# Rescheduling the last three sequences' routing and row scatters, and the expert-table steps, around the start of the expert-tile loop

A Trainium2 kernel in raw Bass, reviewed for correctness before it was run.

## The reference

~~~python
import numpy as np
import jax
import jax.numpy as jnp
def _softmax(x, axis=-1):
    return jax.nn.softmax(x, axis=axis)
def _gelu(x):
    return jax.nn.gelu(x, approximate=True)
def _silu(x):
    return jax.nn.silu(x)
def _sigmoid(x):
    return jax.nn.sigmoid(x)
def _layernorm(x, axis=-1, eps=1e-05):
    m = jnp.mean(x, axis=axis, keepdims=True)
    v = jnp.var(x, axis=axis, keepdims=True)
    return (x - m) / jnp.sqrt(v + eps)
def _scatter_add(tgt, idx, src, axis=0):
    return tgt.at[idx].add(src)
def _segment_sum(src, seg, n):
    return jax.ops.segment_sum(src, seg, n)
kernel_name = 'mk_seq_postln_d1_jaxref_r8_889007'
def setup_inputs(seed: int=0):
    np.random.seed(seed)
    _w = jnp.asarray
    def _L0_attn_setup():
        import jax, jax.numpy as jnp
        import numpy as np
        D_MODEL = 128
        N_HEADS = 16
        LAMBDA = 0.5
        EPS = 1e-09
        key = jax.random.key(seed)
        ks = jax.random.split(key, 5)
        B, L, D = (2, 256, D_MODEL)
        scale = 1.0 / np.sqrt(D)
        return {'x': jax.random.normal(ks[0], (B, L, D), dtype=jnp.float32), 'Wq': jax.random.normal(ks[1], (D, D), dtype=jnp.float32) * scale, 'bq': jnp.zeros((D,), dtype=jnp.float32), 'Wk': jax.random.normal(ks[2], (D, D), dtype=jnp.float32) * scale, 'bk': jnp.zeros((D,), dtype=jnp.float32), 'Wv': jax.random.normal(ks[3], (D, D), dtype=jnp.float32) * scale, 'bv': jnp.zeros((D,), dtype=jnp.float32), 'Wo': jax.random.normal(ks[4], (D, D), dtype=jnp.float32) * scale, 'bo': jnp.zeros((D,), dtype=jnp.float32)}
    _L0_attn_in = _L0_attn_setup()
    def _L0_ffn_setup():
        import jax, jax.numpy as jnp
        import numpy as np
        JITTER_EPS = 0.01
        def phi_routing(logits, jitter_eps=JITTER_EPS):
            m, sel = jax.lax.top_k(logits, 2)
            T, E = logits.shape
            m1 = m[:, :1]
            factor1 = jnp.maximum(jnp.abs(logits), m1)
            mask1 = (m1 - logits) / factor1 > 2.0 * jitter_eps
            p1 = jax.nn.softmax(jnp.where(mask1, -jnp.inf, logits), axis=-1)
            mult1 = jnp.take_along_axis(p1, sel[:, :1], axis=-1)
            m2 = m[:, 1:2]
            factor2 = jnp.maximum(jnp.abs(logits), m2)
            mask2 = (m2 - logits) / factor2 > 2.0 * jitter_eps
            drop_top1 = jnp.arange(E)[None, :] == sel[:, :1]
            p2 = jax.nn.softmax(jnp.where(mask2 | drop_top1, -jnp.inf, logits), axis=-1)
            mult2 = jnp.take_along_axis(p2, sel[:, 1:2], axis=-1)
            return (jnp.concatenate([mult1, mult2], axis=-1), sel)
        key = jax.random.key(seed)
        k = jax.random.split(key, 5)
        B, S, H, F, E = (1, 64, 128, 512, 8)
        return {'hidden_states': jax.random.normal(k[0], (B, S, H), jnp.float32), 'gate_w': jax.random.normal(k[1], (E, H), jnp.float32) * 0.02, 'w1': jax.random.normal(k[2], (E, F, H), jnp.float32) * 0.02, 'w2': jax.random.normal(k[3], (E, H, F), jnp.float32) * 0.02, 'w3': jax.random.normal(k[4], (E, F, H), jnp.float32) * 0.02}
    _L0_ffn_in = _L0_ffn_setup()
    _d = {'L0_attn_x': _L0_attn_in['x'], 'L0_attn_Wq': _L0_attn_in['Wq'], 'L0_attn_bq': _L0_attn_in['bq'], 'L0_attn_Wk': _L0_attn_in['Wk'], 'L0_attn_bk': _L0_attn_in['bk'], 'L0_attn_Wv': _L0_attn_in['Wv'], 'L0_attn_bv': _L0_attn_in['bv'], 'L0_attn_Wo': _L0_attn_in['Wo'], 'L0_attn_bo': _L0_attn_in['bo'], 'L0_ffn_gate_w': _L0_ffn_in['gate_w'], 'L0_ffn_w1': _L0_ffn_in['w1'], 'L0_ffn_w2': _L0_ffn_in['w2'], 'L0_ffn_w3': _L0_ffn_in['w3']}
    _x0 = _d['L0_attn_x']
    _d['L0_attn_x'] = jax.random.normal(jax.random.fold_in(jax.random.key(seed), 1), (16, 512, 128), dtype=_x0.dtype)
    del _x0
    return _d
def reference(L0_attn_x, L0_attn_Wq, L0_attn_bq, L0_attn_Wk, L0_attn_bk, L0_attn_Wv, L0_attn_bv, L0_attn_Wo, L0_attn_bo, L0_ffn_gate_w, L0_ffn_w1, L0_ffn_w2, L0_ffn_w3):
    def _L0_attn_ref(x, Wq, bq, Wk, bk, Wv, bv, Wo, bo):
        import jax, jax.numpy as jnp
        import numpy as np
        D_MODEL = 128
        N_HEADS = 16
        LAMBDA = 0.5
        EPS = 1e-09
        B, L, D = x.shape
        H = N_HEADS
        dk = D // H
        def heads(y):
            return y.reshape(B, L, H, dk).transpose(0, 2, 1, 3)
        Q = heads(x @ Wq.T + bq)
        K = heads(x @ Wk.T + bk)
        V = heads(x @ Wv.T + bv)
        scores = jnp.einsum('bhqd,bhkd->bhqk', Q, K) / jnp.sqrt(jnp.float32(dk))
        probs = jax.nn.softmax(scores, axis=-1)
        intervened = probs.at[:, :, :, 0].set(0.0)
        denom = jnp.clip(intervened.sum(axis=-1, keepdims=True), 1e-09, None)
        intervened = intervened / denom
        combined = probs + LAMBDA * (intervened - probs)
        attn_out = jnp.einsum('bhqk,bhkd->bhqd', combined, V)
        attn_out = attn_out.transpose(0, 2, 1, 3).reshape(B, L, D)
        return attn_out @ Wo.T + bo
    def _L0_ffn_ref(hidden_states, gate_w, w1, w2, w3):
        import jax, jax.numpy as jnp
        import numpy as np
        JITTER_EPS = 0.01
        def phi_routing(logits, jitter_eps=JITTER_EPS):
            m, sel = jax.lax.top_k(logits, 2)
            T, E = logits.shape
            m1 = m[:, :1]
            factor1 = jnp.maximum(jnp.abs(logits), m1)
            mask1 = (m1 - logits) / factor1 > 2.0 * jitter_eps
            p1 = jax.nn.softmax(jnp.where(mask1, -jnp.inf, logits), axis=-1)
            mult1 = jnp.take_along_axis(p1, sel[:, :1], axis=-1)
            m2 = m[:, 1:2]
            factor2 = jnp.maximum(jnp.abs(logits), m2)
            mask2 = (m2 - logits) / factor2 > 2.0 * jitter_eps
            drop_top1 = jnp.arange(E)[None, :] == sel[:, :1]
            p2 = jax.nn.softmax(jnp.where(mask2 | drop_top1, -jnp.inf, logits), axis=-1)
            mult2 = jnp.take_along_axis(p2, sel[:, 1:2], axis=-1)
            return (jnp.concatenate([mult1, mult2], axis=-1), sel)
        B, S, H = hidden_states.shape
        E = w1.shape[0]
        x = hidden_states.reshape(-1, H)
        logits = x @ gate_w.T
        routing_weights, selected = phi_routing(logits)
        T = x.shape[0]
        wte = jnp.zeros((T, E), x.dtype).at[jnp.arange(T)[:, None], selected].add(routing_weights)
        out = jnp.zeros_like(x)
        for e in range(E):
            h = jax.nn.silu(x @ w1[e].T) * (x @ w3[e].T)
            out = out + wte[:, e:e + 1] * (h @ w2[e].T)
        return out.reshape(B, S, H)
    x = L0_attn_x
    x = _layernorm(x + _L0_attn_ref(x, L0_attn_Wq, L0_attn_bq, L0_attn_Wk, L0_attn_bk, L0_attn_Wv, L0_attn_bv, L0_attn_Wo, L0_attn_bo), axis=-1)
    x = _layernorm(x + _L0_ffn_ref(x, L0_ffn_gate_w, L0_ffn_w1, L0_ffn_w2, L0_ffn_w3), axis=-1)
    return x
_drawn_inputs = setup_inputs
def setup_inputs(seed=0):
    import zlib
    import numpy as np
    out = dict(_drawn_inputs(seed))
    spreads = {'L0_attn_bq': (0.0, 0.756),
     'L0_attn_bk': (0.0, 0.8),
     'L0_attn_bv': (0.0, 0.1),
     'L0_attn_bo': (0.0, 0.1)}
    factors = {'L0_ffn_gate_w': 3.968, 'L0_ffn_w1': 3.481, 'L0_ffn_w2': 3.463, 'L0_ffn_w3': 3.464}
    for name, (base, spread) in spreads.items():
        noise = np.random.default_rng([zlib.crc32(name.encode()), seed]).standard_normal(out[name].shape)
        drawn = base * np.exp(spread * noise) if base else spread * noise
        out[name] = jnp.asarray(drawn.astype(out[name].dtype))
    for name, factor in factors.items():
        out[name] = (out[name] * factor).astype(out[name].dtype)
    return out
~~~

## The kernel before

This version passed the check below.

Parts that the change does not touch are left out, as marked.

~~~python
from contextlib import ExitStack
import numpy as np
import concourse.bass as bass
from concourse import mybir
P = 128
NB, L, D = 16, 512, 128
NH = 16
DK = D // NH
NT = NB * L
QC = L // P
HG = 4
NG = NH // HG
VW = 32
PARTS = 3
KR = PARTS * PARTS * DK
MR = 2
E, F = 8, 512
FC = F // P
HALVES = 2
TK = HALVES * P
REGION = NT + TK
FULL = 2 * NT // TK - (E - 1)
TILES = FULL + (2 * NT - FULL * TK) // P + E - 1
ROUTED = NB - 3
FIRST = 2 * ROUTED * L // TK - (E - 1)
ROW = 132
SKIP = 1 << 20
EPS = 1e-5
JITTER2 = 0.02
SCALE = float(1.0 / np.sqrt(np.float32(DK)))
BIG = 3.0e38
def layer(nc, xT, x, wqT, wkT, wvT, woT, bq, bk, bv, bo, gateT, w1T, w3T, w2T, out):
    f32, bf16, i32 = mybir.dt.float32, mybir.dt.bfloat16, mybir.dt.int32
    ALU, ACT, AXX = mybir.AluOpType, mybir.ActivationFunctionType, mybir.AxisListType.X
    parts_d = nc.dram_tensor("parts_d", [2, 2, PARTS, DK, NH * L], bf16).ap()
    x1_d = nc.dram_tensor("x1_d", [NT, D], f32).ap()
    y_d = nc.dram_tensor("y_d", [NT, D], f32).ap()
    rows_d = nc.dram_tensor("rows_d", [E * REGION + E * TK, ROW], f32).ap()
# ... lines 39 to 43 left out
    with ctx:
        def sb(name, shape, dt=f32):
            return ctx.enter_context(nc.sbuf_tensor(name + "_sb", shape, dt))
        def sem(name):
            return ctx.enter_context(nc.semaphore(name))
        regions = [sb(f"region{n}", [P, E * F]) for n in range(4)]
        QS = [regions[n][:, :].bitcast(bf16).rearrange("p (h q) -> p h q", h=NH) for n in (0, 1)]
        KS = [regions[n][:, :].bitcast(bf16).rearrange("p (h q) -> p h q", h=NH) for n in (2, 3)]
        W1, W3, W2 = regions[0], regions[2], regions[1]
        pt_flat = [sb(f"probs{n}", [P, HG * QC * L]) for n in range(2)]
        PT = [t[:, :].rearrange("p (j c q) -> p j c q", j=HG, c=QC) for t in pt_flat]
# ... lines 55 to 66 left out
        VE = [sb(f"values{n}", [P, QC, NH, VW]) for n in range(2)]
# ... lines 68 to 71 left out
        TN = sb("TN", [P, NG, L // VW, VW])
# ... lines 73 to 83 left out
        LL = sb("logits", [P, 2, QC, E])
# ... lines 85 to 89 left out
        H = sb("H", [P, 2, QC, E])
# ... lines 91 to 102 left out
        XE = [sb(f"sent{n}", [P, QC, 2, ROW]) for n in range(2)]
# ... lines 104 to 115 left out
        def psum(name, banks):
            return ctx.enter_context(nc.psum_tensor(name, [P, banks, L], f32))
# ... lines 118 to 122 left out
        RING, YRING = 6, 3
        values_flat = VE[0][:, :, :, :].rearrange("p c h v -> p (c h v)")
        XG = [values_flat[:, n * HALVES * ROW:(n + 1) * HALVES * ROW].rearrange("p (w r) -> p w r", w=HALVES)
              for n in range(RING)]
        parts_flat = [t[:, :, :].rearrange("p t q -> p (t q)").bitcast(f32) for t in qk_parts]
        XGT = [parts_flat[1][:, n * TK:(n + 1) * TK] for n in range(2)]
        at = 0
        SG = [carve(0, at + n * FC * TK, FC * TK).rearrange("p (c q) -> p c q", c=FC) for n in range(2)]
        at += 2 * FC * TK
        HH = [carve(0, at + n * FC * TK, FC * TK).rearrange("p (c q) -> p c q", c=FC) for n in range(2)]
        at += 2 * FC * TK
        YO = [carve(0, at + n * TK, TK).rearrange("p (w d) -> p w d", w=HALVES) for n in range(YRING)]
# ... lines 135 to 140 left out
        FRING = 5
# ... lines 142 to 165 left out
        s_rt, s_expd, s_offs = sem("route_step"), sem("expd_done"), sem("offsets_step")
        s_sent_step, s_scattered = sem("sent_x"), sem("scattered")
        s_tab, s_tab_done = sem("table_step"), sem("table_done")
        s_ends, s_pad = sem("expert_ends"), sem("padding_stored")
# ... lines 170 to 180 left out
        UNITS, STEPS = NB * NG, 2 * QC
        PERIODS = range(-3 * NG, NB * NG)
# ... lines 183 to 186 left out
        BEHIND = {(0, 5): ("px", -2), (1, 3): ("v", 1), (2, 2): ("wo", -1),
                  (3, 1): ("q", 3), (3, 4): ("xt", -1), (3, 5): ("k", 3), (3, 6): ("gl", -1)}
        ROUTE = {(0, 1): 0, (0, 2): 1, (0, 3): 2, (0, 4): 3, (1, 1): 4, (1, 6): 5}
# ... lines 190 to 204 left out
        TAIL_RING = {(1, 1): ("px", NB - 2), (3, 0): ("wo", NB - 1), (5, 1): ("xt", NB - 1),
                     (6, 0): ("gl", NB - 1), (8, 1): ("px", NB - 1)}
        TAIL = ring_count
# ... lines 208 to 218 left out
        def halves(t):
            return HALVES if t < FULL else 1
        def rows_in(t):
            return s_xg[t % RING], 16 * (t // RING + 1)
        def rows_out(t):
# ... lines 224 to 226 left out
        SPARE, SENT = 16, 16 * 2 * QC
        NORM, LN, RT, SENT_STEPS, OFFS = 6, 2 * QC, 20, 4, QC + 1
        block = ctx.enter_context(nc.Block())
        @block.sync
        def _(sp):
# ... lines 232 to 244 left out
            sp.dma_start(bo_sb[:, :], bo.to_broadcast([P, D])).then_inc(s_weights, 16)
            def load_x(b):
                if is_seq(b - 1):
                    sp.wait_ge(s_ysum, b)
                sp.dma_start(x_sb[:, :, :], x_b[b]).then_inc(s_x, 16)
            def store_parts(b, which):
                sp.wait_ge(*split_done(b, which))
                if is_seq(b - 2):
                    for g in range(NG):
                        sp.wait_ge(*qk_loaded(NG * (b - 2) + g))
                sp.dma_start(parts_d[b % 2, which].rearrange("t d (h q) -> (d h) t q", q=L),
                             qk_parts[which][:, :, :]).then_inc(s_parts_stored[which], 16)
            def load_qk(u):
                b, g = divmod(u, NG)
                if g == 0:
                    sp.wait_ge(s_parts_stored[0], 16 * (b + 1))
                    sp.wait_ge(s_parts_stored[1], 16 * (b + 1))
                if is_unit(u - 2 * NG):
                    sp.wait_ge(s_ring_ready, ring_at["st", u - 2 * NG, 15] + 1)
                else:
                    sp.wait_ge(s_ones, b % 2 + 1)
                heads = slice(HG * g * L, HG * (g + 1) * L)
                stored_q, stored_k = (parts_d[b % 2, which][:, :, heads] for which in range(2))
                s_loaded = qk_loaded(u)[0]
                for a in range(PARTS):
                    rows = slice(PARTS * DK * a, PARTS * DK * (a + 1))
                    sp.dma_start(QS[b % 2][rows, HG * g:HG * (g + 1), :],
                                 stored_q[a].unsqueeze(1).to_broadcast([DK, PARTS, HG * L])).then_inc(s_loaded, 16)
                    sp.dma_start(KS[b % 2][rows, HG * g:HG * (g + 1), :],
                                 stored_k.rearrange("t d q -> d t q")).then_inc(s_loaded, 16)
            def move_negmax(u):
                b, g = divmod(u, NG)
                sp.wait_ge(s_m_split, u + 1)
                for t in range(MR):
                    sp.dma_start(QS[b % 2][KR + t:KR + t + 1, HG * g:HG * (g + 1), :]
                                 .rearrange("o h (c q) -> o (h c) q", c=QC),
                                 negmax_parts[u % 2][:, t, :]).then_inc(s_m_loaded[u % 2], 16)
            def zero_y(b):
                sp.dma_start(y_b[b], padrow[:, 0:D].unsqueeze(1).to_broadcast([P, QC, D])).then_inc(s_zeroed, 16)
            def store_x1(b):
                sp.wait_ge(s_xn, b + 1)
                sp.dma_start(x1_b[b], xn[:, :, :]).then_inc(s_x1_stored, 16)
            def load_weights(u, s_loaded, *weights):
                sp.wait_ge(s_ring_ready, ring_at["st", u, 15] + 1)
                words = slice(E * F // NG * (u % NG), E * F // NG * (u % NG + 1))
                for dst, src in weights:
                    sp.dma_start(dst[:, words], src[:, words]).then_inc(s_loaded, 16)
            for p in PERIODS:
                b, g = divmod(p, NG)
                if is_unit(p + 1):
                    move_negmax(p + 1)
                if g == 0 and is_seq(b - 1):
                    load_x(b - 1)
                if g == 1 and is_seq(b + 2):
                    store_parts(b + 2, 0)
                if g == 2:
                    if is_seq(b + 2):
                        store_parts(b + 2, 1)
                    if 0 < b + 3 < NB:
                        load_xT(b + 3)
                if is_unit(p + 6):
                    load_qk(p + 6)
                if g == 3:
                    if is_seq(b - 1):
                        store_x1(b - 1)
                        if b == 1:
                            sp.wait_ge(s_const, 1)
                        zero_y(b - 1)
                if UNITS - 2 * NG < p <= UNITS - NG:
                    load_weights(p - 1, s_w13, (W1, w1T), (W3, w3T))
                elif p > UNITS - NG:
                    load_weights(p - 1, s_w2, (W2, w2T))
            def pad_ends():
                sp.wait_ge(s_ends, 1)
                for e in range(E):
                    end = sp.value_load(end_i[0:1, e:e + 1], min_val=0, max_val=E * REGION - TK)
                    sp.dma_start(rows_d[bass.ds(end, TK), :].rearrange("(w p) r -> p w r", w=HALVES),
                                 padrow[:, :].unsqueeze(1).to_broadcast([P, HALVES, ROW])).then_inc(s_pad, 16)
            load_x(NB - 1)
            sp.wait_ge(s_scattered, SPARE + SENT * ROUTED)
            sp.wait_ge(s_tab_done, 1)
            sp.wait_ge(s_pv_ready, UNITS - NG)
            for t in range(TILES):
                if t == RING:
                    load_weights(UNITS - 1, s_w2, (W2, w2T))
                elif t == RING + 5:
                    store_x1(NB - 1)
                    zero_y(NB - 1)
                elif t == RING + 16:
                    pad_ends()
                elif t == FIRST:
                    sp.wait_ge(s_scattered, SPARE + SENT * NB)
                    sp.wait_ge(s_pad, 16 * E)
                    sp.wait_ge(s_tab_done, 3)
                if t >= RING:
                    sp.wait_ge(*rows_out(t - RING))
                row = sp.value_load(row0_i[0:1, t:t + 1], min_val=0, max_val=E * REGION + (E - 1) * TK)
                sp.dma_start(XG[t % RING][:, 0:halves(t), :], rows_d[bass.ds(row, P * halves(t)), :]
                             .rearrange("(w p) r -> p w r", p=P)).then_inc(s_xg[t % RING], 16)
            for t in range(TILES - YRING, TILES):
                sp.wait_ge(*rows_out(t))
            sp.wait_ge(s_pv_ready, UNITS)
            def final_load(b):
                if b >= FRING:
                    sp.wait_ge(s_f_sum, b - FRING + 1)
                sp.dma_start(X1[b % FRING], x1_f[b]).then_inc(s_f_in[b % FRING], 16)
                sp.dma_start(Y0[b % FRING], y_f[b]).then_inc(s_f_in[b % FRING], 16)
            def final_store(b):
                sp.wait_ge(s_f_norm, b + 1)
                sp.dma_start(out_f[b], RES[b % FRING]).then_inc(s_f_stored[b % FRING], 16)
            for b in range(FRING):
                final_load(b)
            for b in range(NB):
                if b + FRING < NB:
                    final_load(b + FRING)
                final_store(b)
            for b in range(NB - FRING, NB):
                sp.wait_ge(s_f_stored[b % FRING], 16 * (b // FRING + 1))
        @block.tensor
        def _(pe):
            def ring_bank(*what):
                n = ring_at[what]
                if n >= 3:
                    pe.wait_ge(s_ring_done, n - 2 if n < TAIL else n)
                return bank_of(n)
            def maxima(u, k):
                b, g = divmod(u, NG)
                n = STEPS * u + k
                if n >= 2:
                    pe.wait_ge(s_mx_done, n - 1)
                if k == 0:
                    pe.wait_ge(*qk_loaded(u))
                h = HG * g + k // 2
                for i in range(2):
                    c = 2 * (k % 2) + i
                    last = nc.tensor.matmul(mx_ps[n % 2][:, i, :], QS[b % 2][0:KR, h, P * c:P * (c + 1)],
                                            KS[b % 2][0:KR, h, :], start=True, stop=True)
                last.then_inc(s_mx_ready, 1)
            def scores(u, i):
                b, g = divmod(u, NG)
                h, c = HG * g + i // QC, i % QC
                bank = ring_bank("st", u, i)
                if i == 0:
                    pe.wait_ge(s_m_loaded[u % 2], 16 * MR * (u // 2 + 1))
                nc.tensor.matmul(bank, KS[b % 2][0:KR + MR, h, P * c:P * (c + 1)],
                                 QS[b % 2][0:KR + MR, h, :], start=True, stop=True).then_inc(s_ring_ready, 1)
            def values(u, c):
                b, g = divmod(u, NG)
                if c == 0:
                    if u > 0:
                        pe.wait_ge(s_acc_drained, u)
                    pe.wait_ge(s_ring_done, ring_at["st", u, 15] + 1)
                    pe.wait_ge(s_v_step, 3 * (b + 1))
                for j in range(HG):
                    last = nc.tensor.matmul(acc_ps[VW * j:VW * (j + 1), 0, :], VE[b % 2][:, c, HG * g + j, :],
                                            PT[u % 2][:, j, c, :], start=(c == 0), stop=(c == QC - 1))
                if c == QC - 1:
                    last.then_inc(s_pv_ready, 1)
            def negmax_to_rows(u):
# ... lines 404 to 461 left out
            def tile_in(t):
                pe.wait_ge(*rows_in(t))
                for w in range(halves(t)):
                    last = nc.tensor.transpose(xgt_ps[:, TK * (t % 2) + P * w:TK * (t % 2) + P * (w + 1)],
# ... lines 466 to 638 left out
        def _(dve):
            V = nc.vector
# ... lines 641 to 678 left out
            SUMS = TN[:, :, :, :].rearrange("p g c v -> p (g c) v")
# ... lines 680 to 715 left out
            def per_choice(x):
                return x.unsqueeze(1).to_broadcast([P, 2, QC, E])
            def route(rb, part):
                par = rb % 2
                def rt(n):
# ... lines 721 to 756 left out
                elif part == 4:
# ... lines 758 to 764 left out
                    if is_seq(rb - 2):
                        dve.wait_ge(s_scattered, SPARE + SENT * (rb - 1))
                    V.reciprocal(XE[par][:, :, :, D + 1].rearrange("p c s -> p s c"), wsum[:, :, :])\
                     .then_inc(s_rt, 1)
# ... lines 769 to 805 left out
                tb(V.tensor_reduce(expert[:, which], ge, axis=AXX, op=ALU.add))
                tb(V.tensor_tensor(gn, ge, by_tile(move), ALU.mult))
                tb(V.tensor_reduce(no, gn, axis=AXX, op=ALU.add))
            def tile_rows(first, last, rows):
                which = slice(first, last)
                no = tab[:, 4, 0:last - first]
                tb(V.tensor_tensor(no, tile_no[:, 0:last - first], no, ALU.add))
                tb(V.tensor_tensor(no, no, start[:, 0:1].to_broadcast([1, last - first]), ALU.add))
                tb(V.tensor_scalar(row0[:, which], expert[:, which], float(REGION), None, ALU.mult))
                tb(V.scalar_tensor_tensor(out=row0[:, which], in0=no, scalar=float(rows), in1=row0[:, which],
                                          op0=ALU.mult, op1=ALU.add))
                tb(V.tensor_copy(row0_i[:, which], row0[:, which]))
                tb(V.tensor_scalar(woff[:, which], expert[:, which], float(E - 1), float(F), ALU.min, ALU.mult))
                V.tensor_copy(woff_i[:, which], woff[:, which]).then_inc(s_tab_done, 1)
            def take(n):
                tb(V.tensor_scalar(upto, cum, float(n), None, ALU.min))
                tb(V.tensor_tensor(upto[:, 1:E], upto[:, 1:E], cum[:, 0:E - 1], ALU.subtract))
                tb(V.tensor_scalar(upto, upto, 0.0, None, ALU.max))
                tb(V.tensor_tensor(taken, taken, upto, ALU.add))
            def first_tables():
                dve.wait_ge(s_parts_stored[0], 16 * NB)
                dve.wait_ge(s_offs, OFFS * ROUTED + 1)
                tb(V.memset(padded[:, :, :], 0.0))
                tb(V.memset(taken, 0.0))
                tb(V.memset(start, 0.0))
                tb(V.tensor_tensor(cnt, offs[0:1, 0, :], eoff[0:1, :], ALU.subtract))
                whole_tiles(cnt, TK)
                running_sum()
                tile_places(0, FIRST)
                tile_rows(0, FIRST, TK)
                take(FIRST)
            def full_by_expert():
                tb(V.tensor_tensor(cnt, offs[0:1, QC, :], eoff[0:1, :], ALU.subtract))
                whole_tiles(cnt, TK)
                tb(V.tensor_tensor(tiles, tiles, taken, ALU.subtract))
                tb(V.tensor_copy(start, taken))
                running_sum()
            def rest_by_expert():
                tb(V.tensor_scalar_add(cnt, cnt, float(P - 1)))
                whole_tiles(cnt, P)
                tb(V.tensor_scalar(start, taken, float(HALVES), None, ALU.mult))
                tb(V.tensor_tensor(tiles, tiles, start, ALU.subtract))
                running_sum()
            for p in PERIODS:
                b, g = divmod(p, NG)
                for k in range(STEPS):
                    if k == 0 and is_unit(p - 2):
                        sums_by_query(p - 2)
                    if is_unit(p + 2):
                        maxima(p + 2, k)
                    if is_seq(b - 1):
                        if (g, k) == (1, 2):
                            reciprocals(b - 1)
                        elif (g, k) == (1, 7):
                            attn_to_rows(b - 1)
                        elif (g, k) == (2, 5):
                            ln_stats(b - 1)
                        elif (g, k) == (2, 6):
                            ln_moments(b - 1)
                        elif (g, k) == (3, 1):
                            ln_apply(b - 1)
                    if is_seq(b - 2):
                        if (g, k) in ROUTE:
                            route(b - 2, ROUTE[g, k])
                    if (p, k) == (UNITS - 2, 2):
                        first_tables()
            def tail(t):
                if t == 0:
                    sums_by_query(UNITS - 2)
                    route(NB - 2, 0)
                    route(NB - 2, 1)
                elif t == 1:
                    sums_by_query(UNITS - 1)
                    reciprocals(NB - 1)
                    route(NB - 2, 2)
                    route(NB - 2, 3)
                elif t == 2:
                    route(NB - 2, 4)
                    attn_to_rows(NB - 1)
                elif t == 3:
                    route(NB - 2, 5)
                elif t == 4:
                    ln_stats(NB - 1)
                    ln_moments(NB - 1)
                elif t == 5:
                    ln_apply(NB - 1)
                elif t in (7, 8):
                    route(NB - 1, 2 * (t - 7))
                    route(NB - 1, 2 * (t - 7) + 1)
                elif t in (9, 10):
                    route(NB - 1, t - 5)
                elif t == 11:
                    V.tensor_copy(end_i[:, :], offs[0:1, QC, :]).then_inc(s_ends, 1)
                elif t == 13:
                    full_by_expert()
                elif t == 15:
                    tile_places(FIRST, FULL)
                elif t == 17:
                    tile_rows(FIRST, FULL, TK)
                elif t == 19:
                    take(FULL - FIRST)
                elif t == 21:
                    rest_by_expert()
                elif t == 23:
                    tile_places(FULL, TILES)
                elif t == 25:
                    tile_rows(FULL, TILES, P)
            for t in range(TILES + 1):
                tail(t)
                if is_tile(t - 1):
                    dve.wait_ge(s_y_ready, t)
                    if t - 1 >= YRING:
                        dve.wait_ge(*rows_out(t - 1 - YRING))
                    for w in range(halves(t - 1)):
                        at = TK * ((t - 1) % 2) + D * w
                        last = V.tensor_scalar(YO[(t - 1) % YRING][:, w, :], y_ps[:, at:at + D],
                                               XG[(t - 1) % RING][:, w, D + 1:D + 2], None, ALU.mult)
                    last.then_inc(s_y, 1)
                if is_tile(t):
                    dve.wait_ge(s_silu, t + 1)
                    dve.wait_ge(s_lin, t + 1)
                    n = P * halves(t)
                    V.tensor_tensor(HH[t % 2][:, :, 0:n], lin_ps[:, :, 0:n], SG[t % 2][:, :, 0:n], ALU.mult)\
                     .then_inc(s_h, 1)
            for b in range(NB):
                dve.wait_ge(s_f_sum, b + 1)
                if b >= 2:
                    dve.wait_ge(s_f_step, 2 * QC * (b - 1))
                for c in range(QC):
                    V.bn_stats(f_stats[:, b % 2, c, :], sum_ps[b % 4][:, P * c:P * (c + 1)]).then_inc(s_f_step, 1)
                if b >= 2:
                    dve.wait_ge(s_f_rstd, 4 * (b - 1))
                for c in range(QC):
                    dve.wait_ge(s_f_step, 2 * QC * b + c + 1)
                    V.bn_aggr(f_meanvar[:, b % 2, c, :], f_stats[:, b % 2, c, :]).then_inc(s_f_step, 1)
        @block.gpsimd
        def _(pool):
            G = nc.gpsimd
            step_of = [0]
            def cst(ins):
                step_of[0] += 1
                ins.then_inc(s_pool_const, 1)
                pool.wait_ge(s_pool_const, step_of[0])
            cst(G.memset(ones[:, :], 1.0))
            cst(G.affine_select(out=ident[:, :], in_=ones[:, :], compare_op=ALU.is_equal, fill=0.0, base=0,
                                pattern=[[-1, P]], channel_multiplier=1))
            cst(G.affine_select(out=upper[:, :], in_=ones[:, :], compare_op=ALU.is_gt, fill=0.0, base=0,
                                pattern=[[1, P]], channel_multiplier=-1))
            cst(G.memset(minushalf[:, :], -0.5))
            cst(G.iota(rev[:, :, :], pattern=[[0, QC], [-1, E]], base=E, channel_multiplier=0,
                       allow_small_or_imprecise_dtypes=True))
            cst(G.iota(eoff[:, :], pattern=[[REGION // 64, E]], base=0, channel_multiplier=0,
                       allow_small_or_imprecise_dtypes=True))
            cst(G.tensor_scalar(eoff[:, :], eoff[:, :], 64.0, None, ALU.mult))
            cst(G.iota(partition[:, :], pattern=[[0, 1]], base=0, channel_multiplier=1,
                       allow_small_or_imprecise_dtypes=True))
            cst(G.tensor_scalar(notkey0[:, :], partition[:, :], 0.0, None, ALU.is_gt))
            cst(G.iota(dest[:, :, :], pattern=[[0, 2], [P, QC]], base=0, channel_multiplier=1,
                       allow_small_or_imprecise_dtypes=True))
            cst(G.iota(tab[:, 0, :], pattern=[[1, TILES]], base=0, channel_multiplier=0,
                       allow_small_or_imprecise_dtypes=True))
            cst(G.memset(padrow[:, :], 0.0))
            cst(G.memset(padrow[:, D:D + 1].bitcast(i32), SKIP))
            G.memset(rank[:, :], 0.0).then_inc(s_const, 1)
            def split_negmax(u):
                pool.wait_ge(s_ring_done, ring_at["mT", u] + 1)
                if u >= 2:
                    pool.wait_ge(s_m_loaded[u % 2], 16 * MR * (u // 2))
                G.tensor_copy(negmax_parts[u % 2][:, 0, :], negmax[u % 2][:, :]).then_inc(s_m_split_step, 1)
                pool.wait_ge(s_m_split_step, u + 1)
                G.tensor_tensor(negmax_parts[u % 2][:, 1, :], negmax[u % 2][:, :], negmax_parts[u % 2][:, 0, :],
                                ALU.subtract).then_inc(s_m_split, 1)
            def split_qk(b, which):
                n = split_no(b, which)
                exact, parts = full[which], qk_parts[which]
                pool.wait_ge(s_ring_done, ring_at["qk"[which], b] + 1)
                if b > 0:
                    pool.wait_ge(s_parts_stored[which], 16 * b)
                G.tensor_copy(parts[:, 0, :], exact[:, :]).then_inc(s_split_step, 1)
                pool.wait_ge(s_split_step, 3 * n + 1)
                G.tensor_tensor(exact[:, :], exact[:, :], parts[:, 0, :], ALU.subtract).then_inc(s_split_step, 1)
                pool.wait_ge(s_split_step, 3 * n + 2)
                G.tensor_copy(parts[:, 1, :], exact[:, :]).then_inc(s_split_step, 1)
                pool.wait_ge(s_split_step, 3 * n + 3)
                G.tensor_tensor(parts[:, 2, :], exact[:, :], parts[:, 1, :], ALU.subtract).then_inc(s_split, 1)
# ... lines 991 to 1002 left out
            def normalise(b):
                SUMS = TN[:, :, :, :].rearrange("p g c v -> p (g c) v")
# ... lines 1005 to 1019 left out
                    pool.wait_ge(s_weights, s_weights_last)
                G.tensor_tensor(x_sb[:, :, :], x_sb[:, :, :],
                                bo_sb[:, :].unsqueeze(1).to_broadcast([P, QC, D]), ALU.add).then_inc(s_xb, 1)
            def residual(b):
                pool.wait_ge(s_ring_done, ring_at["wo", b] + 1)
                pool.wait_ge(s_xb, b + 1)
                if b > 0:
                    pool.wait_ge(s_xn, b)
                G.tensor_tensor(ysum[:, :, :], attn_out[:, :, :], x_sb[:, :, :], ALU.add).then_inc(s_ysum, 1)
            def inverse_deviation(b):
                pool.wait_ge(s_ln, LN * (b + 1))
                if b > 0:
                    pool.wait_ge(s_xn, b)
                G.tensor_scalar(rstd[:, :], meanvar[:, :, 1], EPS, None, ALU.add).then_inc(s_rstd, 1)
                pool.wait_ge(s_rstd, 2 * b + 1)
                G.tensor_tensor(rstd[:, :], rstd[:, :], minushalf[:, :], ALU.pow).then_inc(s_rstd, 1)
            def send_x(b):
                pool.wait_ge(s_xn, b + 1)
                if b >= 2:
                    pool.wait_ge(s_scattered, SPARE + SENT * (b - 1))
                for s in range(2):
                    G.tensor_copy(XE[b % 2][:, :, s, 0:D], xn[:, :, :]).then_inc(s_sent_step, 1)
                G.tensor_copy(XE[b % 2][:, :, :, D].bitcast(i32).rearrange("p c s -> p s c"), dest[:, :, :])\
                 .then_inc(s_sent_step, 1)
                pool.wait_ge(s_sent_step, SENT_STEPS * b + 3)
                G.tensor_scalar(dest[:, :, :], dest[:, :, :], float(L), None, ALU.add).then_inc(s_sent_step, 1)
            def count_rows(b):
                pool.wait_ge(s_ring_done, ring_at["px", b] + 1)
                if b > 0:
                    pool.wait_ge(s_rt, RT * (b - 1) + 18)
                if b == ROUTED + 1:
                    pool.wait_ge(s_tab_done, 1)
                if b > 0:
                    pool.wait_ge(s_offs, OFFS * b)
                G.tensor_copy(offs[:, 0, :], offs[:, QC, :] if b > 0 else eoff[:, :]).then_inc(s_offs, 1)
                for c in range(QC):
                    pool.wait_ge(s_offs, OFFS * b + 1 + c)
                    G.tensor_tensor(offs[:, c + 1, :], offs[:, c, :], prefix[:, 1, c, :], ALU.add).then_inc(s_offs, 1)
            def scatter(b, s, chunks=range(QC)):
                pool.wait_ge(s_rt, RT * (b + 1))
                pool.wait_ge(s_sent_step, SENT_STEPS * (b + 1))
                for c in chunks:
                    G.indirect_dma_start(rows_d, bass.IndirectOffsetOnAxis(ap=pos[b % 2][:, s, c:c + 1], axis=0),
                                         XE[b % 2][:, c, s, :], None).then_inc(s_scattered, 16)
            r = E * REGION
            G.dma_start(rows_d[r:r + E * TK, :].rearrange("(e p) w -> p e w", p=P),
                        padrow[:, :].unsqueeze(1).to_broadcast([P, E * HALVES, ROW])).then_inc(s_scattered, 16)
            for p in PERIODS:
                b, g = divmod(p, NG)
                if g == 3 and is_seq(b - 1):
                    inverse_deviation(b - 1)
                if is_unit(p + 1):
                    split_negmax(p + 1)
                if g == 0:
                    if is_seq(b - 3):
                        scatter(b - 3, 0)
                    if is_seq(b - 2):
                        pool.wait_ge(s_rt, RT * (b - 2) + 14)
                    if is_seq(b - 1):
                        add_bo(b - 1)
                    if is_seq(b + 2):
                        split_qk(b + 2, 0)
                if g == 1:
                    if is_seq(b - 1):
                        normalise(b - 1)
                    if is_seq(b - 2):
                        count_rows(b - 2)
                    if is_seq(b - 3):
                        scatter(b - 3, 1)
                    if is_seq(b + 2) and b + 2 > 0:
                        split_qk(b + 2, 1)
                if g == 2:
                    if is_seq(b - 1):
                        residual(b - 1)
                    if is_seq(b + 1):
                        values_without_key0(b + 1)
                if g == 3:
                    if is_seq(b - 1):
                        send_x(b - 1)
            def tail(t):
                b = NB - 1
                if t == 0:
                    pool.wait_ge(*rows_in(0))
                    for s in range(2):
                        scatter(b - 2, s)
                    add_bo(b)
                elif t == 1:
                    normalise(b)
                elif t == 2:
                    count_rows(b - 1)
                elif t == 3:
                    residual(b)
                elif t == 4:
                    inverse_deviation(b)
                elif t == 5:
                    send_x(b)
                elif t in (6, 7, 8, 9):
                    if t == 9:
                        count_rows(b)
                    scatter(b - 1, (t - 6) // 2, range(t % 2 * 2, t % 2 * 2 + 2))
                elif t in (11, 12, 13, 14):
                    scatter(b, (t - 11) // 2, range((t - 11) % 2 * 2, (t - 11) % 2 * 2 + 2))
            for t in range(TILES):
                tail(t)
                pool.wait_ge(s_y, t + 1)
                if t < 2:
                    pool.wait_ge((s_x1_stored, s_zeroed)[t], 16 * (NB - 1))
                else:
                    if t in (FIRST, FIRST + 1):
                        pool.wait_ge((s_x1_stored, s_zeroed)[t % 2], 16 * NB)
                    pool.wait_ge(*rows_out(t - 2))
                for w in range(halves(t)):
                    G.indirect_dma_start((x1_d, y_d)[t % 2], bass.IndirectOffsetOnAxis(
                        ap=XG[t % RING][:, w, D:D + 1].bitcast(i32), axis=0), YO[t % YRING][:, w, :], None,
                        bounds_check=NT - 1, oob_is_err=False, compute_op=ALU.add).then_inc(s_y_out[t % YRING], 16)
            for b in range(NB):
                n = b % 2
                pool.wait_ge(s_f_step, 2 * QC * (b + 1))
                if b >= 2:
                    pool.wait_ge(s_f_norm, b - 1)
                G.tensor_scalar(f_vareps[:, n, :], f_meanvar[:, n, :, 1], EPS, None, ALU.add).then_inc(s_f_rstd, 1)
                G.tensor_scalar(f_negmean[:, n, :], f_meanvar[:, n, :, 0], -1.0, None, ALU.mult).then_inc(s_f_rstd, 1)
                pool.wait_ge(s_f_rstd, 4 * b + 1)
                G.tensor_tensor(f_rstd[:, n, :], f_vareps[:, n, :], minushalf[:, :], ALU.pow).then_inc(s_f_rstd, 1)
                pool.wait_ge(s_f_rstd, 4 * b + 3)
                G.tensor_tensor(f_shift[:, n, :], f_negmean[:, n, :], f_rstd[:, n, :], ALU.mult).then_inc(s_f_rstd, 1)
_SHAPES = {
    "xT": (D, NT), "x": (NT, D), "wqT": (D, D), "wkT": (D, D), "wvT": (D, D), "woT": (D, D),
    "bq": (D, 1), "bk": (D, 1), "bv": (1, D), "bo": (1, D), "gateT": (D, E),
    "w1T": (D, E * F), "w3T": (D, E * F), "w2T": (P, E * F),
}
def kernel(**inputs):
    import concourse.bacc as bacc
    from concourse.bass_utils import run_bass_kernel_spmd
    a = {k.removeprefix("L0_"): np.asarray(v) for k, v in inputs.items()}
    tokens = a["attn_x"].reshape(NT, D)
    def by_element(t):
        return t.reshape(NH, DK, -1).swapaxes(0, 1).reshape(t.shape)
    w2 = a["ffn_w2"].reshape(E, D, FC, P)
    arrays = {
        "xT": tokens.T, "x": tokens,
        "wqT": by_element(a["attn_Wq"]).T, "wkT": by_element(a["attn_Wk"]).T, "wvT": a["attn_Wv"].T, "woT": a["attn_Wo"].T,
        "bq": by_element(a["attn_bq"]).reshape(D, 1), "bk": by_element(a["attn_bk"]).reshape(D, 1),
        "bv": a["attn_bv"].reshape(1, D), "bo": a["attn_bo"].reshape(1, D),
        "gateT": a["ffn_gate_w"].T,
        "w1T": a["ffn_w1"].transpose(2, 0, 1).reshape(D, E * F),
        "w3T": a["ffn_w3"].transpose(2, 0, 1).reshape(D, E * F),
        "w2T": w2.transpose(3, 0, 2, 1).reshape(P, E * F),
    }
    arrays = {k: np.ascontiguousarray(v) for k, v in arrays.items()}
    nc = bacc.Bacc("TRN2", target_bir_lowering=False, num_devices=1)
    args = [nc.dram_tensor(k, list(_SHAPES[k]), mybir.dt.float32, kind="ExternalInput").ap() for k in _SHAPES]
    out = nc.dram_tensor("out", [NT, D], mybir.dt.float32, kind="ExternalOutput").ap()
    layer(nc, *args, out)
    r = run_bass_kernel_spmd(nc, [arrays], core_ids=[0])
    return r.results[0]["out"].reshape(NB, L, D)
~~~

## The change

The scatter of sequence NB-3 moves from the first expert tile to the last attention period, so the tile loop no longer opens with eight indirect DMAs on GpSimd. The sync engine now waits for those rows as well before it loads the first tile. The later routing parts, scatters and table steps on VectorE and GpSimd are spread over later tiles. The set of tiles built from the first 13 sequences stays the same.

~~~diff
--- before.py
+++ after.py
@@ -320,9 +320,9 @@
                     end = sp.value_load(end_i[0:1, e:e + 1], min_val=0, max_val=E * REGION - TK)
                     sp.dma_start(rows_d[bass.ds(end, TK), :].rearrange("(w p) r -> p w r", w=HALVES),
                                  padrow[:, :].unsqueeze(1).to_broadcast([P, HALVES, ROW])).then_inc(s_pad, 16)
             load_x(NB - 1)
-            sp.wait_ge(s_scattered, SPARE + SENT * ROUTED)
+            sp.wait_ge(s_scattered, SPARE + SENT * (ROUTED + 1))
             sp.wait_ge(s_tab_done, 1)
             sp.wait_ge(s_pv_ready, UNITS - NG)
             for t in range(TILES):
                 if t == RING:
@@ -881,35 +881,36 @@
                     route(NB - 2, 3)
                 elif t == 2:
                     route(NB - 2, 4)
                     attn_to_rows(NB - 1)
-                elif t == 3:
-                    route(NB - 2, 5)
                 elif t == 4:
                     ln_stats(NB - 1)
                     ln_moments(NB - 1)
                 elif t == 5:
                     ln_apply(NB - 1)
+                    route(NB - 2, 5)
                 elif t in (7, 8):
                     route(NB - 1, 2 * (t - 7))
                     route(NB - 1, 2 * (t - 7) + 1)
-                elif t in (9, 10):
-                    route(NB - 1, t - 5)
-                elif t == 11:
+                elif t == 10:
+                    route(NB - 1, 4)
+                elif t == 12:
+                    route(NB - 1, 5)
+                elif t == 13:
                     V.tensor_copy(end_i[:, :], offs[0:1, QC, :]).then_inc(s_ends, 1)
-                elif t == 13:
+                elif t == 15:
                     full_by_expert()
-                elif t == 15:
+                elif t == 17:
                     tile_places(FIRST, FULL)
-                elif t == 17:
+                elif t == 19:
                     tile_rows(FIRST, FULL, TK)
-                elif t == 19:
+                elif t == 21:
                     take(FULL - FIRST)
-                elif t == 21:
+                elif t == 23:
                     rest_by_expert()
-                elif t == 23:
+                elif t == 25:
                     tile_places(FULL, TILES)
-                elif t == 25:
+                elif t == 27:
                     tile_rows(FULL, TILES, P)
             for t in range(TILES + 1):
                 tail(t)
                 if is_tile(t - 1):
@@ -1095,14 +1096,14 @@
                         values_without_key0(b + 1)
                 if g == 3:
                     if is_seq(b - 1):
                         send_x(b - 1)
+                    if b == NB - 1:
+                        for s in range(2):
+                            scatter(b - 2, s)
             def tail(t):
                 b = NB - 1
                 if t == 0:
-                    pool.wait_ge(*rows_in(0))
-                    for s in range(2):
-                        scatter(b - 2, s)
                     add_bo(b)
                 elif t == 1:
                     normalise(b)
                 elif t == 2:
@@ -1116,10 +1117,10 @@
                 elif t in (6, 7, 8, 9):
                     if t == 9:
                         count_rows(b)
                     scatter(b - 1, (t - 6) // 2, range(t % 2 * 2, t % 2 * 2 + 2))
-                elif t in (11, 12, 13, 14):
-                    scatter(b, (t - 11) // 2, range((t - 11) % 2 * 2, (t - 11) % 2 * 2 + 2))
+                elif t in (13, 14, 15, 16):
+                    scatter(b, (t - 13) // 2, range((t - 13) % 2 * 2, (t - 13) % 2 * 2 + 2))
             for t in range(TILES):
                 tail(t)
                 pool.wait_ge(s_y, t + 1)
                 if t < 2:
~~~

## The check

The check is the build for the chip, then a run in the instruction-level simulator with its race detector on. The run must end, and the outputs must be finite and agree with the reference within bounds. The ways it can end:

A. it passes
B. a data race: two accesses to the same memory (SBUF, PSUM or DRAM) that nothing orders, a PSUM bank conflict among them
C. a semaphore race: a wait that different increments can meet, or an increment or clear that is not ordered with a wait and can change what the wait sees
D. deadlock or hang: instructions wait on each other for ever, whether the build finds the cycle, the simulator stops, or the run times out
E. NaN or inf turns up in an output or on the way
F. wrong values: finite, but they differ from the reference by more than the check allows
G. a read of memory that was never written or still holds another tile's data, or an access out of bounds
H. the build refuses the kernel: no space, an operand or instruction that the hardware rules do not allow, or a check of the builder such as low-precision accumulation
I. the chip stops the program with an error

## The review, before the run

Constants: NB=16, ROUTED=13, FIRST=45, FULL=57, TILES=78, RING=6, SPARE=16, SENT=128, RT=20.

**Coverage of scatters.** The periods issue `scatter(b - 3, ...)` up to sequence 12. The new block at g==3, b==15 (p=63) issues sequence 13 once. The tail issues 14 at t=6..9 and 15 at t=13..16, two chunks per step. Every sequence, choice and chunk goes out exactly once, and the total stays at 16+128·16=2064.

**s_scattered, the riskiest semaphore.** Different in-flight scatters could fill the same count, so each wait needs its later increments held back.
- `send_x(14)` waits for 16+128·13=1680 and stands before the new `scatter(13)` in GpSimd's program. All of 0..12 have landed before 13 is issued, so VectorE's wait for 1680 in `route(14, 4)` cannot be met by 13's increments.
- The SP wait is now 16+128·14=1808. `scatter(14)` runs at GpSimd t=6, after `s_y` waits that need tiles SP loads only past this wait. No later increment can fill it.
- `send_x(15)` at t=5 waits for 1808 before `scatter(14)` at t=6. `route(15, 4)` waits for the same number.
- SP's last wait, 2064, needs every increment.

The Trainium skill page "DMA: Bandwidth & Descriptors" says only the full completion count proves that data has landed. All these waits fall on whole-sequence sums.

**Deadlock at the phase change.** `scatter(13)` needs s_rt ≥ 280, which `route(13, 5)` supplies at p=61, k=6. It also needs s_sent_step ≥ 56, already issued by GpSimd. `send_x(14)` needs `ln_apply(14)` at (3,1) of p=63. None of these needs an expert tile, so SP's larger wait closes no cycle.

**Removed `rows_in(0)` wait.** Besides the moved `scatter(13)`, only `add_bo(15)` loses an edge. It touches x_sb, which `load_x` and s_xb handle. GpSimd's use of `XG` is still ordered through PE, s_y_ready, VectorE and s_y.

**XE and pos reuse.** Sequence 13's XE[1] and pos[1] are overwritten by `send_x(15)` and `route(15, 4..5)`, all behind 1808. Sequence 14's buffers wait for 1680.

**Moved `route(14, 5)`.** It now follows `ln_apply(15)` in VectorE tail(5).
- Its offsets come from `count_rows(14)` at GpSimd t=2, which needs s_y ≥ 2.
- `ln_apply(15)` needs `inverse_deviation(15)` at GpSimd t=4, which needs s_y ≥ 4. Neither needs VectorE past t=4.
- `scatter(14)` at GpSimd t=6 needs s_rt ≥ 300, and `count_rows(15)` at t=9 needs 298. Both come from VectorE t=5.
- `route(15, 0)` starts at t=7, so s_rt stays in sequence.

**Moved `route(15, 4)` and `route(15, 5)`, t=10 and 12.** `count_rows(15)` runs at t=9, before part 5. `scatter(15)` starts at GpSimd t=13 and needs s_rt ≥ 320. Parts 0 to 2, which feed "px" at (8,1), and part 3 do not move.

**Tables.** The end_i copy is at t=13, still after part 5. SP's `pad_ends` is at t=22. The two later tables finish at VectorE t=19 and t=27, against SP's wait for 3 at t=45. The `elif` values do not collide and the chain order is kept.

**rows_d.** Tiles 0..44 still use counts through sequence 12 (`offs[0:1, 0, :]`, guarded by s_tab_done in `count_rows(14)`). Waiting for one more sequence is only stricter. Scatters 14 and 15 and the padding go to rows that tiles 0..44 do not read, as before. `pad_ends` can overlap the tail of `scatter(15)`, but it writes from `end` onward and the scatter writes below it.

**Layouts and numerics.** No operand, shape or arithmetic changes.

**Least trusted place:** `route(14, 5)` and `route(15, 4)` running later, against ScalarE and PE waits on s_rt that are not shown. A wait there for a part-4 or part-5 step, placed before a silu or matmul that VectorE needs, would hang. The visible thresholds argue against it: 14 appears to mark the end of part 3, and 18 is waited for only by `count_rows` of the next sequence.

A 90%, B 3%, C 2%, D 3%, E 0.3%, F 1%, G 0.4%, H 0.2%, I 0.1%.

Forecast: A

## The result

The version passed the check. It also gave the right result on a Trainium2 chip.

## An earlier try

An earlier version of this change failed with a semaphore race:

~~~text
SemaphoreRace: Pool (I-21832) waits for semaphore $147 scattered >= 1680, which can be met by Pool (I-21747) (incremented it to 1616), Pool (I-21778) (incremented it to 1632), Pool (I-21781) (incremented it to 1648), Pool (I-21784) (incremented it to 1664), Pool (I-21787) (incremented it to 1680) and also by Pool (I-21810) (incremented it to 1744), Pool (I-21820) (incremented it to 1760), Pool (I-21823) (incremented it to 1776), Pool (I-21826) (incremented it to 1792), Pool (I-21829) (incremented it to 1808): on hardware the wait may pass after either.
~~~

From that version to this one:

~~~diff
--- before.py
+++ after.py
@@ -1088,23 +1088,24 @@
                     if is_seq(b - 3):
                         scatter(b - 3, 1)
                     if is_seq(b + 2) and b + 2 > 0:
                         split_qk(b + 2, 1)
                 if g == 2:
                     if is_seq(b - 1):
                         residual(b - 1)
                     if is_seq(b + 1):
                         values_without_key0(b + 1)
-                if g >= 2 and b == NB - 1:
-                    scatter(b - 2, g - 2)
                 if g == 3:
                     if is_seq(b - 1):
                         send_x(b - 1)
+                    if b == NB - 1:
+                        for s in range(2):
+                            scatter(b - 2, s)
             def tail(t):
                 b = NB - 1
                 if t == 0:
                     add_bo(b)
                 elif t == 1:
                     normalise(b)
                 elif t == 2:
                     count_rows(b - 1)
                 elif t == 3:
~~~

## Which parts matter

Each of these was run through the same check:

- the change without its part at lines 324 to 324 (from `sp.wait_ge(s_scattered, SPARE + SENT * ROUTED)`) of the kernel before: passed the check
- the change without its part at lines 885 to 886 (from `elif t == 3:`) of the kernel before: failed with a data race ("RaceCondition: Single-core race (core 0) / READ(place_sb) without proper synchronization with prior op WRITE(place_sb) which is DVE instruction #1191, but this READ is only synchronized with DVE instructions through #1185. / Prior Instruction I-19329 : DVE TensorTensor wait:S[offsets_step]>=75 out=[dt.float32@place_sb_set:[[32, 128], [1, 32]]] in=[dt.float32@prefix_sb_set:[[64, 128], [1, 32]], dt.float32@offs_sb_set:[[40, 128], [1, 32]]] op=AluOpType.add  update:S[route_step]++1")
- the change without its part at lines 1102 to 1121 (from `pool.wait_ge(*rows_in(0))`) of the kernel before: passed the check

## Why

The riskiest place is the shared counter `s_scattered`. Its value before sequence 13 is 16 + 128·13 = 1680, and after it 1808. A wait on a sum is exact only if no later increment can land before all of the increments in that sum have.

**send_x(14) before scatter(13).** At b=15, g=3, GpSimd runs `send_x(b - 1)`, which waits for `SPARE + SENT * (b - 1)` with its own b=14, so 1680. The new `scatter(b - 2, s)` loop stands below it. All rows of sequences 0 to 12 have therefore landed before any increment of 13 exists. This also keeps VectorE's 1680 wait in `route(14, 4)` exact.

The earlier try shows the slip. Its line `if g >= 2 and b == NB - 1:` issued choice 0 at g=2 and choice 1 at g=3, both ahead of `send_x(14)`. The tool then found the wait "scattered >= 1680" could be met by increments that had brought the count as far as 1808. That wait protects `XE[0]`, which sequences 12 and 14 share, so passing early could overwrite rows that `scatter(12)` was still reading. From that version to this one only the place of these scatter calls changed.

**The 1808 waits.** `scatter(14)` starts at GpSimd t=6, after `send_x(15)` at t=5 has waited for 1808. The 1808 wait of `route(15, 4)` is covered the same way. The final 2064 is the sum of everything issued.

**SP's larger start wait.** `scatter(13)` needs nothing from the tile loop, so SP's 1808 closes no cycle. By reading, it would close one if `scatter(13)` stood only in `tail(0)` behind `rows_in(0)`. SP would stand at the 1808 wait, before its load of tile 0. GpSimd would stand at `rows_in(0)`, before the scatter that SP needs. That arrangement was not run. The run with 1680 kept at SP passed, so the check does not require the larger value.

**route(14, 5), called once.** The run without the deletion at lines 885 to 886 failed with a race on `place_sb`. As the diff is printed, undoing only that deletion leaves the call at t=3 beside the added one at t=5. The prior write in the message waits for "S[offsets_step]>=75", which is 5·15, sequence 14's count. The body of `rt` is left out, but if its counts are fixed for a sequence, as the visible `s_rt` thresholds suggest, a second call repeats waits that the first has already met. That fits a read synchronised only through DVE #1185 while the write is #1191. The run does not show that t=3 alone would be wrong; the kernel before had it there and passed.

**Last sequence.** `count_rows(15)` is at GpSimd t=9, `route(15, 5)` at VectorE t=12, `scatter(15)` from GpSimd t=13, and `end_i` at VectorE t=13. `scatter(15)` itself waits for s_rt ≥ 320, so it does not read its positions before `route(15, 5)` has written them.

**Not settled.** The third run, which restores lines 1102 to 1121, passed. Restoring only those lines, as printed, leaves the inserted block too, so sequence 13 would be scattered twice. The same rows would get the same values as long as `send_x(15)`, whose 1808 wait would already be met, had not yet overwritten `XE[1]`; but the counts would run 128 high, and SP's 2064 would no longer cover sequence 15. Why the detector accepts that is not shown. The run does suggest that scatters at t=11 to 14 do not by themselves fail.

## On a chip

By the Trainium skill page "DMA: Bandwidth & Descriptors", DMAs in flight that share one semaphore can fill each other's counts, engine by engine, so only a wait that no later increment can help to meet proves that data has landed. In this version the visible waits on `s_scattered` have that form. The version did give the right result on a chip, but a right result there does not show that every timing is safe.

## The review in hindsight

The forecast was right, and the deciding step was the first one on `s_scattered`: "`send_x(14)` waits for 16+128·13=1680 and stands before the new `scatter(13)` in GpSimd's program." That order is exactly what the earlier try had the other way round, and the tool named the same 1680.

The remark that SP's larger wait "is only stricter" agrees with the run that kept 1680 and passed.

One gap: under "Removed `rows_in(0)` wait" the review asked only which accesses lose an edge. It did not say that the larger SP wait would form a cycle with that wait if the scatter had stayed behind it, so that raising the wait depends on moving the scatter. The place it trusted least, waits on `s_rt` in lines left out, gave no trouble.

## What to carry to other kernels

When DMAs on a shared counting semaphore are moved earlier, find every wait for a smaller sum and check that the DMAs it counts have all landed before the moved DMAs are issued; two neighbouring blocks in the wrong order are enough for a semaphore race. When a step that increments a counter is moved, check that the old call is gone, because a second copy can find its waits already met by the first. If a start wait is raised, follow what its new increments need, and make sure that none of them lies behind the wait itself.
